# A change to a kernel

A Trainium2 kernel in Tile. Each change is traced through the code before it is run; then its result is given, and at the end why.

## The inputs

The reference program's inputs, by name, type and shape:

~~~text
L0_attn_input_tensor: float32 [8, 512, 256]
L0_attn_ln_gamma: float32 [256]
L0_attn_ln_beta: float32 [256]
L0_attn_W_in: float32 [256, 1160]
L0_attn_b_in: float32 [1160]
L0_attn_A_log: float32 [8]
L0_attn_D_skip: float32 [8]
L0_attn_dt_bias: float32 [8]
L0_attn_W_out: float32 [512, 256]
L0_attn_b_out: float32 [256]
L0_ffn_Wq: float32 [256, 256]
L0_ffn_bq: float32 [256]
L0_ffn_Wk: float32 [256, 256]
L0_ffn_bk: float32 [256]
L0_ffn_Wv: float32 [256, 256]
L0_ffn_bv: float32 [256]
L0_ffn_Wo: float32 [256, 256]
L0_ffn_bo: float32 [256]
L0_ffn_router_w: float32 [256, 1]
L0_ffn_router_b: float32 [1]
L0_ffn_W1: float32 [4, 256, 1024]
L0_ffn_b1: float32 [4, 1024]
L0_ffn_W2: float32 [4, 1024, 256]
L0_ffn_b2: float32 [4, 256]
L0_ffn_ln1_g: float32 [256]
L0_ffn_ln1_b: float32 [256]
L0_ffn_ln2_g: float32 [256]
L0_ffn_ln2_b: float32 [256]
~~~

## The kernel

This version passes the check below. Parts that the changes do not touch are left out, as marked.

~~~python
from contextlib import ExitStack
import concourse.bass as bass
import concourse.tile as tile
from concourse import mybir
from concourse.masks import make_identity, make_upper_triangular, make_lower_triangular
from concourse._compat import with_exitstack
F32 = mybir.dt.float32
FR = mybir.dt.float32r
BF = mybir.dt.bfloat16
I32 = mybir.dt.int32
AF = mybir.ActivationFunctionType
ALU = mybir.AluOpType
AX = mybir.AxisListType
P = 128
DM = 256
KD = DM // P
BATCH = 8
SEQ = 512
NC = SEQ // P
INNER = 512
STATE = 64
MH = 8
MHD = INNER // MH
PROJ = 2 * INNER + 2 * STATE + MH
AH = 16
AD = DM // AH
SLOT = 32
NG = AH * SLOT // P
GH = P // SLOT
NE = 4
DFF = 1024
NF = DFF // P
EPS = 1e-5
R_GAM = 0
R_BET = 2
R_BQ = 4
R_BK = 6
R_BV = 8
R_BIN = 10
R_ALL = 19
@with_exitstack
def mamba_attention_experts(ctx: ExitStack, tc: tile.TileContext, x, ln_g, ln_b, W_in, b_in, A_log, D_skip, dt_bias, W_out,
                            b_out, Wq, bq, Wk, bk, Wv, bv, Wo, bo, router_w, router_b, W1, b1, W2, b2, ln1_g, ln1_b, ln2_g,
                            ln2_b, out):
    nc = tc.nc
    PSUM = bass.MemoryType.PSUM
    cp = ctx.enter_context(tc.tile_pool(name="const", bufs=1))
    small = ctx.enter_context(tc.tile_pool(name="small", bufs=3))
    def const(shape, name, dtype=F32, pool=cp):
        return pool.tile(shape, dtype, tag=name, name=name)
    xv = x.rearrange("b (c p) d -> b p c d", p=P)
    ov = out.rearrange("b (c p) d -> b p c d", p=P)
    orow = out.rearrange("b s d -> (b s) d")
    NT = BATCH * NC + NE - 1
    ystack = ExitStack()
    yp = ystack.enter_context(tc.tile_pool(name="ypool", bufs=1, side="right"))
    Y = [const([P, NC, DM + 1], f"y{b}", pool=yp) for b in range(BATCH)]
    KEY = const([P, BATCH * NC], "KEY")
    ROW = const([P, BATCH * NC], "ROW", I32)
    TE, TE1, TE2, TE3 = (const([1, NT], f"TE{i}", I32) for i in range(4))
    drs = ctx.enter_context(tc.tile_pool(name="d_sorted", bufs=1, space=bass.MemoryType.DRAM))
    SX = drs.tile([NT * P, DM + 1], F32, tag="SX", name="SX")
    def Yx(b):
        return Y[b][:, :, 0:DM]
    ident = const([P, P], "ident")
    make_identity(nc, ident)
    mhalf = const([P, NC], "mhalf")
    nc.gpsimd.memset(mhalf, -0.5)
    col = const([P, R_ALL], "col")
    def bcast(vec, n, name, pool=cp):
        t = const([P, n], name, pool=pool)
        nc.scalar.dma_start(out=t, in_=vec.partition_broadcast(P))
        return t
    g1_bc = bcast(ln1_g, DM, "g1_bc")
    b1_bc = bcast(ln1_b, DM, "b1_bc")
    g2_bc = bcast(ln2_g, DM, "g2_bc")
    rb_bc = bcast(router_b, 1, "rb_bc")
    rw_bc = bcast(router_w.rearrange("d o -> (d o)"), DM, "rw_bc")
    def over_tiles(t):
        return t[:, None, :].to_broadcast([P, NC, DM])
    def moments(src, tag):
        st = small.tile([P, NC, 6], F32, tag="bn_st", name=f"st_{tag}")
        mv = small.tile([P, NC, 2], F32, tag="bn_mv", name=f"mv_{tag}")
        for c in range(NC):
            nc.vector.bn_stats(st[:, c, :], src[:, c, :])
            nc.vector.bn_aggr(mv[:, c, :], st[:, c, :])
        ve = small.tile([P, NC], F32, tag="bn_ve", name=f"ve_{tag}")
        nc.vector.tensor_scalar(ve, mv[:, :, 1], EPS, None, ALU.add)
        rstd = small.tile([P, NC], F32, tag="bn_rs", name=f"rs_{tag}")
        nc.gpsimd.tensor_tensor(rstd, ve, mhalf, ALU.pow)
        return mv, rstd
    def normalize(dst, src, tag):
        mv, rstd = moments(src, tag)
        for c in range(NC):
            nc.vector.tensor_scalar(dst[:, c, :], src[:, c, :], mv[:, c, 0:1], rstd[:, c : c + 1], ALU.subtract, ALU.mult)
    MV = const([P, BATCH, NC, 2], "MV")
# ... lines 97 to 130 stand in the diff
                    r, h, l = raw[:, k, us], hi[:, k, us], lo[:, k, us]
                    if by_head:
                        r = r.rearrange("p (h e) -> p h e", e=AD)
                        h, l = (t.rearrange("p (e h) -> p h e", e=AD) for t in (h, l))
# ... lines 135 to 170 stand in the diff
            nc.vector.scalar_tensor_tensor(dtl[:, k, :], dtw[:, k, :], g, dth[:, k, :], ALU.mult, ALU.subtract)
        SQ = [[const([P, 8, SEQ], f"sq{i}{hf}", BF, pool=wp) for hf in range(2)] for i in range(2)]
        SK = [[const([P, 8, SEQ], f"sk{i}{hf}", BF, pool=wp) for hf in range(2)] for i in range(2)]
        for i in range(2):
            for hf in range(2):
# ... lines 176 to 182 stand in the diff
        for b in range(BATCH):
            nc.gpsimd.iota(Y[b][:, :, DM : DM + 1].bitcast(I32), pattern=[[P, NC], [1, 1]], base=b * SEQ, channel_multiplier=1)
        Vw = [const([P, NC, AH, SLOT], f"Vw{i}", pool=wp) for i in range(2)]
        for v in Vw:
            nc.gpsimd.memset(v, 1.0)
# ... lines 188 to 195 stand in the diff
                    nc.vector.bn_aggr(MV[:, b, c, :], bn[:, c, :])
                ve = small.tile([P, NC], F32, tag="bn_ve", name=f"ve_x{b}")
                nc.vector.tensor_scalar(ve, MV[:, b, :, 1], EPS, None, ALU.add)
                nc.gpsimd.tensor_tensor(RS[:, b, :], ve, mhalf, ALU.pow)
                v2 = small.tile([P, NC], F32, tag="bn_v2", name=f"v2_{b}")
                nc.vector.tensor_tensor(v2, RS[:, b, :], RS[:, b, :], ALU.mult)
                nc.vector.tensor_tensor(v2, v2, MV[:, b, :, 1], ALU.mult)
                nc.vector.tensor_scalar(v2, v2, EPS, None, ALU.add)
# ... lines 204 to 210 stand in the diff
                ps = bank(ps_m, f"ps_t{b}_{k}")
                for c in range(NC):
                    nc.tensor.transpose(ps[:, c * P : (c + 1) * P], Y[b][:, c, k * P : (k + 1) * P], ident)
                hi, lo = st["x"][k]
                nc.scalar.copy(hi, ps)
                nc.vector.tensor_tensor(lo, ps, hi, ALU.subtract)
                if k == KD - 1:
                    nc.gpsimd.tensor_tensor(Yx(b), Yx(b), over_tiles(bo_bc), ALU.add)
            def project(i, hf):
                wh, wl = (Wq2, Wk2)[i]
                ps = bank(ps_m, f"ps_p{b}_{i}_{hf}")
                n = 0
                for k in range(KD):
                    for w, x in ((wh, 0), (wl, 0), (wh, 1)):
# ... lines 225 to 232 stand in the diff
                nc.gpsimd.tensor_tensor(parts[:, 2, :], rest, parts[:, 1, :], ALU.subtract)
                nc.sync.dma_start(out=st["D"][i][:, hf * P : (hf + 1) * P, :].rearrange("x p n -> p x n"), in_=parts)
            def values(cc):
                ps = bank(ps_m, f"ps_v{b}_{cc}")
                for c in range(2):
                    cs = slice((2 * cc + c) * P, (2 * cc + c + 1) * P)
                    n = 0
                    for k in range(KD):
                        for x, w in ((0, 0), (0, 1), (1, 0)):
                            nc.tensor.matmul(ps[:, c * DM : (c + 1) * DM], st["x"][k][x][:, cs], Wv2[w][:, k, :], start=n == 0, stop=n == 3 * KD - 1)
                            n += 1
                nc.scalar.copy(Vw[b % 2][:, 2 * cc : 2 * cc + 2, :, 0:AD], ps.rearrange("p (c h e) -> p c h e", c=2, e=AD))
            def steps():
                ps = bank(ps_m, f"ps_dt{b}")
                for c in range(NC):
                    n = 0
                    for k in range(KD):
                        for x, w in ((0, dth), (0, dtl), (1, dth)):
                            nc.tensor.matmul(ps[:, c * MH : (c + 1) * MH], st["x"][k][x][:, c * P : (c + 1) * P], w[:, k, :],
                                             start=n == 0, stop=n == 3 * KD - 1)
                            n += 1
                d = DTL[:, b * NC : (b + 1) * NC, :]
                nc.vector.tensor_tensor(d, ps[:, 0 : NC * MH].rearrange("p (c h) -> p c h", h=MH),
                                        R2[:, b, :, None].to_broadcast([P, NC, MH]), ALU.mult)
                nc.vector.tensor_tensor(d, d, dtb[:, None, :].to_broadcast([P, NC, MH]), ALU.add)
            def spread(i, hf):
                S = (SQ, SK)[i][b % 2][hf]
                D = st["D"][i][:, hf * P : (hf + 1) * P, :].rearrange("x (e h) n -> x e (h n)", e=AD)
# ... lines 261 to 263 left out
                else:
                    for r, n, x in ((0, 3, 0), (3, 2, 1), (5, 1, 2)):
                        src = D[x : x + 1].to_broadcast([n, AD, 8 * SEQ]) if n > 1 else D[x]
                        nc.sync.dma_start(out=S[16 * r : 16 * (r + n), :, :].rearrange("p h n -> p (h n)"), in_=src)
            return {"norm": norm, "turn": turn, "project": project, "values": values, "steps": steps, "spread": spread}
        def maxima(b):
            mx = [two.tile([P, NC, 8], F32, tag=f"mx{hf}", name=f"mx{b}_{hf}") for hf in range(2)]
            def unit(n):
                h, c = n // 4, n % 4
                ps = bank(ps_a, f"sa{b}_{n}")
                nc.tensor.matmul(ps, SQ[b % 2][h // 8][0:96, h % 8, c * P : (c + 1) * P], SK[b % 2][h // 8][0:96, h % 8, :],
                                 start=True, stop=True)
                nc.vector.tensor_reduce(mx[h // 8][:, c, h % 8 : h % 8 + 1], ps, AX.X, ALU.max, negate=True)
            def finish(hf):
                mp = two.tile([P, NC, 3, 8], BF, tag="mp", name=f"mp{b}_{hf}")
                rest = two.tile([P, NC, 8], F32, tag="mr", name=f"mr{b}_{hf}")
                nc.vector.tensor_copy(mp[:, :, 0, :], mx[hf])
                nc.vector.tensor_tensor(rest, mx[hf], mp[:, :, 0, :], ALU.subtract)
                nc.vector.tensor_copy(mp[:, :, 1, :], rest)
                nc.vector.tensor_tensor(mp[:, :, 2, :], rest, mp[:, :, 1, :], ALU.subtract)
                ps = ps_m.tile([P, 2, 512], BF, tag="bank", name=f"ps_mx{b}_{hf}")
                for c in range(NC):
                    nc.tensor.transpose(ps[0:24, 0, c * P : (c + 1) * P], mp[:, c, :, :].rearrange("p x h -> p (x h)"), identb)
                mt = two.tile([24, SEQ], BF, tag="mt", name=f"mt{b}_{hf}")
                nc.scalar.copy(mt, ps[0:24, 0, :])
                nc.sync.dma_start(out=SQ[b % 2][hf][96:99, :, :], in_=mt)
            return unit, finish
        def outputs(b):
            st = {"N": dr.tile([GH, 2, AD, NG, SEQ], F32, tag="N", name=f"N{b}"), "R": dr.tile([AH, SEQ], F32, tag="R", name=f"R{b}")}
            def scores(g, c):
                ee = three.tile([P, GH, SEQ], F32, tag="ee", name=f"ee{b}_{g}_{c}")
                steps = []
                for j in range(GH):
                    def one_head(j=j):
                        h = 4 * g + j
                        ps = bank(ps_b, f"sb{b}_{g}_{c}_{j}")
                        nc.tensor.matmul(ps, SK[b % 2][h // 8][0:99, h % 8, c * P : (c + 1) * P], SQ[b % 2][h // 8][0:99, h % 8, :],
                                         start=True, stop=True)
                        nc.scalar.activation(ee[:, j, :], ps, AF.Exp)
                    steps.append(one_head)
                return ee, steps
            def av(g, c, ee):
                if c == 0:
                    st["acc"] = bank(ps_v, f"ps_av{b}_{g}")
                acc = st["acc"]
                for j in range(GH):
                    nc.tensor.matmul(acc[j * SLOT : (j + 1) * SLOT, :], Vw[b % 2][:, c, 4 * g + j, :], ee[:, j, :],
                                     start=c == 0, stop=c == NC - 1)
                if c == NC - 1:
                    U = two.tile([P, SEQ], F32, tag="U", name=f"U{b}_{g}")
                    nc.scalar.copy(U, acc)
                    nc.sync.dma_start(out=st["N"].rearrange("j s e g n -> (j s e) g n")[:, g, :], in_=U)
            def divide():
                N, R = st["N"], st["R"]
                st["a"] = one.tile([P, KD, SEQ], F32, tag="at", name=f"at{b}")
                for s in range(2):
                    nc.sync.dma_start(out=st["a"][64 * s : 64 * s + 64, :, :], in_=N[:, 0, :, 2 * s : 2 * s + 2, :])
                den = two.tile([P, 64], F32, tag="den", name=f"den{b}")
                nc.sync.dma_start(out=den, in_=N[:, 1, 0, :, :].rearrange("j g (x n) -> j g x n", x=8))
                nc.vector.reciprocal(den, den)
                nc.sync.dma_start(out=R.rearrange("h (x n) -> (h x) n", x=8), in_=den)
                rb = one.tile([P, KD, SEQ], F32, tag="rb", name=f"rb{b}")
                for s in range(2):
                    for j in range(GH):
                        nc.sync.dma_start(out=rb[64 * s + 16 * j : 64 * s + 16 * j + 16, :, :],
                                          in_=R[4 * j + 2 * s : 4 * j + 2 * s + 2, :].partition_broadcast(16))
                for k in range(KD):
                    nc.gpsimd.tensor_tensor(st["a"][:, k, :], st["a"][:, k, :], rb[:, k, :], ALU.mult)
            def out_proj(cc):
                ps = bank(ps_m, f"ps_wo{b}_{cc}")
                for c in range(2):
                    cs = slice((2 * cc + c) * P, (2 * cc + c + 1) * P)
                    for k in range(KD):
                        nc.tensor.matmul(ps[:, c * DM : (c + 1) * DM], st["a"][:, k, cs], Wo_sb[:, k, :], start=k == 0, stop=k == KD - 1)
                y = Yx(b)[:, 2 * cc : 2 * cc + 2, :]
                nc.vector.tensor_tensor(y, y, ps.rearrange("p (c d) -> p c d", c=2), ALU.add)
            def norm():
# ... lines 341 to 428 stand in the diff
        key = KEY
        nc.vector.tensor_scalar(key, key, rb_bc[:, 0:1], None, ALU.add)
        ki, kf, up = rt([P, N], "ki", I32), rt([P, N], "kf"), rt([P, N], "up")
        nc.vector.tensor_copy(ki, key)
        nc.vector.tensor_copy(kf, ki)
        nc.vector.tensor_tensor(up, kf, key, ALU.is_gt)
        nc.vector.tensor_tensor(kf, kf, up, ALU.subtract)
        nc.vector.tensor_copy(ki, kf)
        nc.vector.tensor_scalar(ki, ki, NE - 1, None, ALU.bitwise_and)
        nc.vector.tensor_copy(kf, ki)
        oh = rt([P, NE, N], "oh")
        for e in range(NE):
            nc.vector.tensor_scalar(oh[:, e, :], kf, float(e), None, ALU.is_equal)
        below = rt([P, P], "below")
        make_upper_triangular(nc, below, val=1.0, diag=False)
        ones = rt([P, P], "ones")
        nc.gpsimd.memset(ones, 1.0)
        ps = ps_r.tile([P, 2 * P], F32, tag="rank", name="ps_rank")
# ... lines 447 to 453 left out
        for i in range(5):
            d, nxt = 1 << i, sums[i % 2]
            nc.vector.tensor_copy(nxt[:, :, 0:d], cur[:, :, 0:d])
            nc.vector.tensor_tensor(nxt[:, :, d:N], cur[:, :, d:N], cur[:, :, 0 : N - d], ALU.add)
            cur = nxt
        ti, tf, base = rt([P, NE], "ti", I32), rt([P, NE], "tf"), rt([P, NE + 1], "base")
        nc.vector.tensor_scalar(tf, cur[:, :, N - 1], float(P - 1), None, ALU.add)
# ... lines 461 to 464 left out
        for e in range(NE):
            nc.vector.tensor_tensor(base[:, e + 1 : e + 2], base[:, e : e + 1], tf[:, e : e + 1], ALU.add)
        row = rt([P, NE, N], "row")
        nc.vector.tensor_tensor(row, cur, count, ALU.subtract)
        nc.vector.tensor_tensor(row, row, ps[:, 0:P].rearrange("p (e t) -> p e t", e=NE), ALU.add)
        nc.vector.scalar_tensor_tensor(row, base[:, 0:NE, None].to_broadcast([P, NE, N]), float(P), row, ALU.mult, ALU.add)
        nc.vector.tensor_tensor(row, row, oh, ALU.mult)
        rowf = rt([P, N], "rowf")
        nc.vector.tensor_tensor(row[:, 0:2, :], row[:, 0:2, :], row[:, 2:4, :], ALU.add)
        nc.vector.tensor_tensor(rowf, row[:, 0, :], row[:, 1, :], ALU.add)
        nc.vector.tensor_copy(ROW, rowf)
        it, te, ge = rt([1, NT], "it"), rt([1, NT], "te"), rt([1, NT], "ge")
        nc.gpsimd.iota(TE, pattern=[[1, NT]], base=0, channel_multiplier=0)
        nc.vector.tensor_copy(it, TE)
        nc.vector.tensor_scalar(te, it, base[0:1, 1:2], None, ALU.is_ge)
        for e in (2, 3):
            nc.vector.tensor_scalar(ge, it, base[0:1, e : e + 1], None, ALU.is_ge)
            nc.vector.tensor_tensor(te, te, ge, ALU.add)
        nc.vector.tensor_copy(TE, te)
        nc.vector.tensor_scalar(TE2, te, float(DM), None, ALU.mult)
        nc.vector.tensor_scalar(TE1, te, float(DFF), None, ALU.mult)
        nc.vector.tensor_scalar(TE3, te, float(DFF * KD), None, ALU.mult)
        for b in range(BATCH):
            for c in range(NC):
                t = b * NC + c
# ... lines 490 to 549 stand in the diff
        NW = PROJ - MH
        NTL = NW // P
        raw = const([P, KD, NW], "W_raw", pool=one)
        nc.sync.dma_start(out=raw, in_=W_in.rearrange("(k p) n -> p k n", p=P)[:, :, 0:NW])
        W_out_sb = const([P, INNER // P, DM], "W_out_sb", pool=wp)
        nc.sync.dma_start(out=W_out_sb, in_=W_out.rearrange("(k p) n -> p k n", p=P))
# ... lines 556 to 562 stand in the diff
            nc.vector.scalar_tensor_tensor(Wl[:, k, :], raw[:, k, :], g, Wh[:, k, :], ALU.mult, ALU.subtract)
        ps = bank(ps_mm, "ps_bias")
        for t in range(NTL):
            for k in range(KD):
                nc.tensor.matmul(ps[:, t : t + 1], raw[:, k, t * P : (t + 1) * P], col[:, R_BET + k : R_BET + k + 1],
                                 start=k == 0, stop=k == KD - 1)
        bias = const([P, NTL], "bias", pool=wp)
        nc.vector.tensor_tensor(bias, ps[:, 0:NTL], col[:, R_BIN : R_BIN + NTL], ALU.add)
        TN = BATCH * NC
        mean, r1 = MV.rearrange("p b c t -> p (b c) t")[:, :, 0], RS.rearrange("p b c -> p (b c)")
        r12, s1, s2 = (const([P, TN], s, pool=wp) for s in ("r12", "s1", "s2"))
        nc.vector.tensor_tensor(r12, r1, R2.rearrange("p b c -> p (b c)"), ALU.mult)
        nc.vector.tensor_scalar(s1, r1, 1.0, None, ALU.add)
        nc.vector.tensor_tensor(s2, r1, mean, ALU.mult)
        KE = 82
        neg = const([64, 64], "neg", pool=one)
        make_lower_triangular(nc, neg, val=-1e30, diag=False)
        d16 = const([P, MH], "d16", pool=one)
        nc.vector.tensor_tensor(d16, ident[:, 64:72], ident[:, 72:80], ALU.add)
        ER = [const([P, MH, 64], f"ER{i}", FR, pool=wp) for i in range(6)]
        sel = const([P, 1], "sel", pool=one)
        nc.vector.tensor_tensor(sel, ident[:, 80:81], ident[:, 81:82], ALU.add)
        LE = [const([P, NC, 2, P], f"LE{i}", FR, pool=wp) for i in range(2)]
        SL = [const([P, NC, 2, STATE], f"SL{i}", pool=wp) for i in range(2)]
        for t in ER:
            nc.vector.tensor_copy(t[64:128], d16[64:128, :, None].to_broadcast([64, MH, 64]))
            nc.vector.tensor_copy(t[0:64], neg[:, None, :].to_broadcast([64, MH, 64]))
        for t in LE:
            nc.vector.tensor_copy(t.rearrange("p c u s -> p (c u s)"), sel.to_broadcast([P, NC * 2 * P]))
            for c in range(NC):
                nc.vector.tensor_copy(t[0:64, c, 0, 0:64], ident[0:64, 0:64])
                nc.vector.tensor_copy(t[0:64, c, 1, 64:128], ident[0:64, 0:64])
        for t in SL:
            for c in range(NC):
                nc.gpsimd.tensor_copy(t[64:128, c, 0, :], ident[64:128, 64:128])
                nc.gpsimd.tensor_copy(t[0:64, c, 1, :], ident[0:64, 0:64])
        D_bc = bcast(D_skip, MH, "D_bc", one)
        dcol = const([P, 4], "dcol", pool=wp)
        for u in range(2):
            nc.vector.tensor_copy(dcol[64 * u : 64 * u + 64, :], D_bc[64 * u : 64 * u + 64, u::2])
        st = {b: {} for b in range(BATCH)}
        def load(b):
            s = st[b]
            xt = two.tile([P, NC, DM], F32, tag="x", name=f"x{b}")
            nc.sync.dma_start(out=xt, in_=xv[b])
            s["xh"] = one.tile([P, NC, DM], F32, tag="xh", name=f"xh{b}")
            s["xr"] = two.tile([P, NC, DM], F32, tag="xr", name=f"xr{b}")
            for c in range(NC):
                t = b * NC + c
                nc.vector.tensor_scalar(s["xh"][:, c, :], xt[:, c, :], mean[:, t : t + 1], r12[:, t : t + 1], ALU.subtract, ALU.mult)
                nc.vector.tensor_scalar(s["xr"][:, c, :], xt[:, c, :], s1[:, t : t + 1], s2[:, t : t + 1], ALU.mult, ALU.subtract)
            nc.gpsimd.tensor_tensor(s["xr"], s["xr"], over_tiles(ob_bc), ALU.add)
            src = DLOG[1].rearrange("x (t h) s -> x h t s", h=MH)[:, :, b * NC : (b + 1) * NC, :]
            for x in range(2):
                for u in range(2):
                    us = slice(64 * u, 64 * u + 64)
                    nc.sync.dma_start(out=LE[b % 2][64 + 8 * x : 72 + 8 * x, :, u, us].bitcast(F32), in_=src[x, :, :, us])
        def turn(b, k):
            s = st[b]
            ps = bank(ps_mm, f"ps_u{b}_{k}")
            for c in range(NC):
                nc.tensor.transpose(ps[:, c * P : (c + 1) * P], s["xh"][:, c, k * P : (k + 1) * P], ident)
            hi, lo = (one.tile([P, SEQ], FR, tag=f"u{i}{k}", name=f"u{i}{k}_{b}") for i in "hl")
            nc.scalar.copy(hi, ps)
            nc.vector.tensor_tensor(lo, ps, hi, ALU.subtract)
            s["u", k] = hi, lo
        def project(b, t):
            s = st[b]
            ps = bank(ps_mm, f"ps_p{b}_{t}")
            i = 0
            for k in range(KD):
                hi, lo = s["u", k]
                for w, u in ((Wh, hi), (Wl, hi), (Wh, lo)):
# ... lines 636 to 638 left out
            if t < 4:
                if t == 0:
                    s["z"] = two.tile([P, 4, SEQ], F32, tag="z", name=f"z{b}")
                nc.scalar.activation(s["z"][:, t, :], ps, AF.Identity, bias=bc)
            elif t < 8:
                if t == 4:
                    s["xs"] = two.tile([P, 4, SEQ], F32, tag="xs", name=f"xs{b}")
# ... lines 646 to 660 left out
        def xtok(b, c):
# ... lines 662 to 669 left out
            s["xd", c] = two.tile([P, 4, P], F32, tag="xd", name=f"xd{b}_{c}")
            nc.gpsimd.tensor_tensor(s["xd", c], s["xs"][:, :, c * P : (c + 1) * P],
                                    dcol[:, :, None].to_broadcast([P, 4, P]), ALU.mult)
        cnt = [0]
        def decay(b, i):
# ... lines 675 to 692 left out
        def step(b, i):
# ... lines 694 to 696 left out
            xh, mm, ed = s["XH", i], s["m", i], s["ed", i]
# ... lines 698 to 750 left out
    with ExitStack() as p2:
        wp = p2.enter_context(tc.tile_pool(name="w2", bufs=1, reuse_waits='tile'))
        two = p2.enter_context(tc.tile_pool(name="e_two", bufs=2, reuse_waits='tile'))
        three = p2.enter_context(tc.tile_pool(name="e_three", bufs=3, reuse_waits='tile'))
        ps_h = p2.enter_context(tc.tile_pool(name="ps_h", bufs=3, reuse_waits='tile', space=PSUM))
        ps_y = p2.enter_context(tc.tile_pool(name="ps_y", bufs=2, reuse_waits='tile', space=PSUM))
        ps_t = p2.enter_context(tc.tile_pool(name="ps_t", bufs=3, reuse_waits='tile', space=PSUM))
        def bank(pool, name):
            return pool.tile([P, 512], F32, tag="bank", name=name)
        def split_weights(name, view, rows):
            hi = const([P, NE, rows * (DFF * KD // rows)], f"{name}_h", FR, pool=wp)
            lo = const([P, NE, rows * (DFF * KD // rows)], f"{name}_l", FR, pool=wp)
            for e in range(NE):
                raw = two.tile([P, DFF * KD], F32, tag="raw", name=f"{name}_raw{e}")
# ... lines 765 to 776 left out
        def load(t):
# ... lines 778 to 782 left out
            xh = two.tile([P, DM], FR, tag="xh", name=f"xh{t}")
            xl = two.tile([P, DM], FR, tag="xl", name=f"xl{t}")
# ... lines 785 to 801 left out
        def turn(t, h):
            hh = two.tile([P, DFF], FR, tag="hh", name=f"hh{t}")
            hl = two.tile([P, DFF], FR, tag="hl", name=f"hl{t}")
# ... lines 805 to 813 left out
        def second(t, xs, hh, hl, off):
# ... lines 815 to 825 left out
            st = small.tile([P, 6], F32, tag="e_st", name=f"st_e{t}")
# ... lines 827 to 837 left out
        xs, xh, xl = load(0)
        h, off = first(0, xs, xh, xl)
        for t in range(NT):
            if t + 1 < NT:
                nxt = load(t + 1)
            hh, hl = turn(t, h)
# ... lines 844 to 853 left out
def kernel(**inputs):
# ... lines 855 to 858 left out
    arrays, args = {}, []
    for name in _INS:
        a = _np.ascontiguousarray(inputs[name])
        arrays[f"in_{name}_dram"] = a
        args.append(nc.dram_tensor(f"in_{name}_dram", a.shape, mybir.dt.from_np(a.dtype), kind="ExternalInput").ap())
    for i, (shape, dtype) in enumerate(_OUTS):
        dt = mybir.dt.from_np(_np.dtype(dtype))
        args.append(nc.dram_tensor(f"out_{i}_dram", shape, dt, kind="ExternalOutput").ap())
# ... lines 867 to 871 left out
~~~

## The check

Each version is built for the chip and then run in the instruction-level simulator with its race detector on. The run must end, and the outputs must be finite and agree with the reference within bounds. A version can fail by a data race, a semaphore race, a deadlock, NaN or inf, wrong values, a read of memory that it has not written, or a refusal by the build. The simulator fills memory that was never written with NaN and refuses most reads of bytes that still belong to an earlier tile. Tile gives a tile its slot at its first write; tiles of one tag take their slots in the order in which the code first writes them, while other ready work may be reordered; a deadlock over slots is found when the kernel is built. The race detector takes semaphore waits and drains, with what follows from them, as order. Queue order serves between TensorE's matmuls and transposes, except in the row-tile case below; on another engine it does not order a compute instruction's write after an earlier compute instruction's read, whatever the distance. It also counts as data races, when nothing orders them, two engines on one PSUM bank and 32-partition quadrant, reads included; two matmuls from different row tiles of one tiling mode into one bank and quadrant; and two Pool instructions in which different Q7 cores both read or both write the same 16 partitions, the cores being counted from each operand's start partition. A wait on an engine's compute instruction covers its earlier compute instructions. Most reads of SBUF or PSUM bytes last written under another tensor's name are refused, padding included.

## Change 1, to the kernel above

~~~diff
--- before.py
+++ after.py
@@ -97,34 +97,34 @@
     RS = const([P, BATCH, NC], "RS")
     R2 = const([P, BATCH, NC], "R2")
     DTL = const([P, BATCH * NC, MH], "DTL")
+    DLOG = [drs.tile([2, BATCH * NC * MH, P], F32, tag=f"DLOG{i}", name=f"DLOG{i}") for i in range(2)]
     with ExitStack() as p1:
-        wp = p1.enter_context(tc.tile_pool(name="aw", bufs=1))
+        ew = p1.enter_context(tc.tile_pool(name="a_ew", bufs=1))
+        eone = p1.enter_context(tc.tile_pool(name="a_eone", bufs=1))
+        etwo = p1.enter_context(tc.tile_pool(name="a_etwo", bufs=2))
+        wp = p1.enter_context(tc.tile_pool(name="a_w", bufs=1))
         one = p1.enter_context(tc.tile_pool(name="a_one", bufs=1))
         two = p1.enter_context(tc.tile_pool(name="a_two", bufs=2))
         three = p1.enter_context(tc.tile_pool(name="a_three", bufs=3))
         dr = p1.enter_context(tc.tile_pool(name="a_dram", bufs=2, space=bass.MemoryType.DRAM))
-        ps_a = p1.enter_context(tc.tile_pool(name="ps_a", bufs=2, space=PSUM))
+        ps_a = p1.enter_context(tc.tile_pool(name="ps_a", bufs=3, space=PSUM))
         ps_b = p1.enter_context(tc.tile_pool(name="ps_b", bufs=2, space=PSUM))
-        ps_v = p1.enter_context(tc.tile_pool(name="ps_v", bufs=2, space=PSUM))
+        ps_v = p1.enter_context(tc.tile_pool(name="ps_v", bufs=1, space=PSUM))
         ps_m = p1.enter_context(tc.tile_pool(name="ps_m", bufs=2, space=PSUM))
         def bank(pool, name):
             return pool.tile([P, 512], F32, tag="bank", name=name)
-        rows = two.tile([R_ALL, P], F32, tag="k1", name="rows")
-        nc.gpsimd.memset(rows, 0.0)
-        nc.scalar.dma_start(out=rows[R_GAM : R_GAM + KD, :], in_=ln_g.rearrange("(k p) -> k p", p=P))
-        nc.scalar.dma_start(out=rows[R_BET : R_BET + KD, :], in_=ln_b.rearrange("(k p) -> k p", p=P))
-        nc.scalar.dma_start(out=rows[R_BIN : R_BIN + PROJ // P, :], in_=b_in[0 : PROJ - MH].rearrange("(k p) -> k p", p=P))
-        for r0, vec in ((R_BQ, bq), (R_BK, bk)):
-            for k in range(KD):
-                nc.scalar.dma_start(out=rows[r0 + k : r0 + k + 1, :],
-                                    in_=vec[k * P : (k + 1) * P].rearrange("(h e) -> e h", e=AD))
-        nc.scalar.dma_start(out=rows[R_BV : R_BV + KD, :].rearrange("k (s x) -> k s x", s=2),
-                            in_=bv.rearrange("(s k x) -> k s x", s=2, k=KD))
-        def split_weight(w, name, scale=1.0, by_head=False):
-            raw = two.tile([P, KD, DM], F32, tag="raw", name=f"raw_{name}")
+        def load_x(b):
+            t = etwo.tile([P, NC, DM], F32, tag="x", name=f"x{b}")
+            nc.sync.dma_start(out=t, in_=xv[b])
+            return t
+        first_x = load_x(0)
+        def raw_weight(w, name):
+            raw = etwo.tile([P, KD, DM], F32, tag="raw", name=f"raw_{name}")
             nc.sync.dma_start(out=raw, in_=w.rearrange("(k p) n -> p k n", p=P))
-            hi = const([P, KD, DM], f"{name}_h", FR, pool=wp)
-            lo = const([P, KD, DM], f"{name}_l", FR, pool=wp)
+            return raw
+        def split_weight(raw, name, scale=1.0, by_head=False):
+            hi = const([P, KD, DM], f"{name}_h", FR, pool=ew)
+            lo = const([P, KD, DM], f"{name}_l", FR, pool=ew)
             for k in range(KD):
                 for u in range(2):
                     us = slice(u * P, (u + 1) * P)
@@ -135,36 +135,48 @@
                     nc.scalar.activation(h, r, AF.Copy, scale=scale)
                     nc.vector.scalar_tensor_tensor(l, r, scale, h, ALU.mult, ALU.subtract)
             return hi, lo
-        Wq2 = split_weight(Wq, "Wq", AD**-0.5, True)
-        Wk2 = split_weight(Wk, "Wk", 1.0, True)
-        Wv2 = split_weight(Wv, "Wv")
+        raw_q, raw_k = raw_weight(Wq, "Wq"), raw_weight(Wk, "Wk")
+        rows = const([R_ALL, P], "rows", pool=ew)
+        for r0, vec in ((R_BQ, bq), (R_BK, bk)):
+            for k in range(KD):
+                nc.scalar.dma_start(out=rows[r0 + k : r0 + k + 1, :],
+                                    in_=vec[k * P : (k + 1) * P].rearrange("(h e) -> e h", e=AD))
+        nc.scalar.dma_start(out=rows[R_GAM : R_GAM + KD, :], in_=ln_g.rearrange("(k p) -> k p", p=P))
+        nc.scalar.dma_start(out=rows[R_BET : R_BET + KD, :], in_=ln_b.rearrange("(k p) -> k p", p=P))
+        nc.scalar.dma_start(out=rows[R_BIN : R_BIN + PROJ // P, :], in_=b_in[0 : PROJ - MH].rearrange("(k p) -> k p", p=P))
+        nc.scalar.dma_start(out=rows[R_BV : R_BV + KD, :].rearrange("k (s x) -> k s x", s=2),
+                            in_=bv.rearrange("(s k x) -> k s x", s=2, k=KD))
+        ps = bank(ps_m, "ps_col")
+        nc.tensor.transpose(ps[:, 0:R_ALL], rows, ident[0:R_ALL, 0:R_ALL])
+        nc.vector.tensor_copy(col, ps[:, 0:R_ALL])
+        nc.vector.tensor_scalar(col[:, R_BQ : R_BQ + KD], col[:, R_BQ : R_BQ + KD], AD**-0.5, None, ALU.mult)
+        Wq2 = split_weight(raw_q, "Wq", AD**-0.5, True)
+        Wk2 = split_weight(raw_k, "Wk", 1.0, True)
+        Wv2 = split_weight(raw_weight(Wv, "Wv"), "Wv")
         Wo_sb = const([P, KD, DM], "Wo_sb", pool=wp)
         Wo_v = Wo.rearrange("(s k j e) n -> s j e k n", s=2, k=KD, j=GH)
         for s in range(2):
             nc.sync.dma_start(out=Wo_sb[64 * s : 64 * s + 64, :, :], in_=Wo_v[s])
         bo_bc = bcast(bo, DM, "bo_bc", wp)
-        dtw = const([P, KD, MH], "dtw", pool=wp)
+        dtw = const([P, KD, MH], "dtw", pool=ew)
         nc.sync.dma_start(out=dtw, in_=W_in.rearrange("(k p) n -> p k n", p=P)[:, :, PROJ - MH : PROJ])
-        dtb = bcast(b_in[PROJ - MH : PROJ], MH, "dtb", wp)
-        dtb2 = bcast(dt_bias, MH, "dtb2", wp)
-        ps = bank(ps_m, "ps_col")
-        nc.tensor.transpose(ps[:, 0:R_ALL], rows, ident[0:R_ALL, 0:R_ALL])
-        nc.vector.tensor_copy(col, ps[:, 0:R_ALL])
-        nc.vector.tensor_scalar(col[:, R_BQ : R_BQ + KD], col[:, R_BQ : R_BQ + KD], AD**-0.5, None, ALU.mult)
-        bvr = two.tile([P, KD, P], F32, tag="raw", name="bvr")
+        dtb = bcast(b_in[PROJ - MH : PROJ], MH, "dtb", ew)
+        dtb2 = bcast(dt_bias, MH, "dtb2", ew)
+        A_bc = bcast(A_log, MH, "A_bc", ew)
+        bvr = etwo.tile([P, KD, P], F32, tag="raw", name="bvr")
         nc.vector.tensor_copy(bvr, col[:, R_BV : R_BV + KD, None].to_broadcast([P, KD, P]))
         ps = bank(ps_m, "ps_bo")
         for k in range(KD):
             nc.tensor.matmul(ps[:, 0:DM], bvr[:, k, :], Wo_sb[:, k, :], start=k == 0, stop=k == KD - 1)
         nc.vector.tensor_tensor(bo_bc, bo_bc, ps[:, 0:DM], ALU.add)
-        dtr = two.tile([P, KD, P], F32, tag="raw", name="dtr")
+        dtr = etwo.tile([P, KD, P], F32, tag="raw", name="dtr")
         nc.vector.tensor_copy(dtr, col[:, R_BET : R_BET + KD, None].to_broadcast([P, KD, P]))
         ps = bank(ps_m, "ps_dtb")
         for k in range(KD):
             nc.tensor.matmul(ps[:, 0:MH], dtr[:, k, :], dtw[:, k, :], start=k == 0, stop=k == KD - 1)
         nc.vector.tensor_tensor(dtb, dtb, dtb2, ALU.add)
         nc.vector.tensor_tensor(dtb, dtb, ps[:, 0:MH], ALU.add)
-        dth, dtl = (const([P, KD, MH], f"dt{s}", FR, pool=wp) for s in "hl")
+        dth, dtl = (const([P, KD, MH], f"dt{s}", FR, pool=ew) for s in "hl")
         for k in range(KD):
             g = col[:, R_GAM + k : R_GAM + k + 1]
             nc.scalar.activation(dth[:, k, :], dtw[:, k, :], AF.Copy, scale=g)
@@ -176,7 +188,7 @@
                 nc.gpsimd.memset(SK[i][hf][96:128, :, :], 1.0)
         identb = const([P, P], "identb", BF, pool=wp)
         nc.vector.tensor_copy(identb, ident)
-        zrow = const([P, DM + 1], "zrow", pool=wp)
+        zrow = etwo.tile([P, DM + 1], F32, tag="raw", name="zrow")
         nc.gpsimd.memset(zrow, 0.0)
         nc.gpsimd.memset(zrow[:, DM : DM + 1].bitcast(I32), 1 << 20)
         nc.sync.dma_start(out=SX.rearrange("(t p) d -> p t d", p=P), in_=zrow[:, None, :].to_broadcast([P, NT, DM + 1]))
@@ -188,8 +200,7 @@
         def prepare(b):
             st = {}
             def norm():
-                x = two.tile([P, NC, DM], F32, tag="x", name=f"x{b}")
-                nc.sync.dma_start(out=x, in_=xv[b])
+                x = load_x(b) if b else first_x
                 bn = small.tile([P, NC, 6], F32, tag="bn_st", name=f"st_x{b}")
                 for c in range(NC):
                     nc.vector.bn_stats(bn[:, c, :], x[:, c, :])
@@ -204,7 +215,7 @@
                 nc.gpsimd.tensor_tensor(R2[:, b, :], v2, mhalf, ALU.pow)
                 for c in range(NC):
                     nc.vector.tensor_scalar(Yx(b)[:, c, :], x[:, c, :], MV[:, b, c, 0:1], RS[:, b, c : c + 1], ALU.subtract, ALU.mult)
-                st["x"] = [(one.tile([P, SEQ], FR, tag=f"xh{k}", name=f"xh{b}_{k}"), one.tile([P, SEQ], FR, tag=f"xl{k}", name=f"xl{b}_{k}"))
+                st["x"] = [(eone.tile([P, SEQ], FR, tag=f"xh{k}", name=f"xh{b}_{k}"), eone.tile([P, SEQ], FR, tag=f"xl{k}", name=f"xl{b}_{k}"))
                            for k in range(KD)]
                 st["D"] = [dr.tile([3, DM, SEQ], BF, tag=f"D{i}", name=f"D{b}_{i}") for i in range(2)]
             def turn(k):
@@ -225,8 +236,8 @@
                         nc.tensor.matmul(ps, w[:, k, hf * P : (hf + 1) * P], st["x"][k][x], start=n == 0, stop=n == 3 * KD - 1)
                         n += 1
                 r = (R_BQ, R_BK)[i] + hf
-                parts = two.tile([P, 3, SEQ], BF, tag="qp", name=f"qp{b}_{i}_{hf}")
-                rest = two.tile([P, SEQ], F32, tag="qr", name=f"qr{b}_{i}_{hf}")
+                parts = etwo.tile([P, 3, SEQ], BF, tag="qp", name=f"qp{b}_{i}_{hf}")
+                rest = etwo.tile([P, SEQ], F32, tag="qr", name=f"qr{b}_{i}_{hf}")
                 nc.scalar.activation(parts[:, 0, :], ps, AF.Identity, bias=col[:, r : r + 1])
                 nc.vector.scalar_tensor_tensor(rest, ps, col[:, r : r + 1], parts[:, 0, :], ALU.add, ALU.subtract)
                 nc.scalar.copy(parts[:, 1, :], rest)
@@ -341,88 +352,110 @@
                 normalize(Yx(b), Yx(b), f"a{b}")
                 nc.gpsimd.tensor_tensor(Yx(b), Yx(b), over_tiles(g1_bc), ALU.mult)
                 nc.gpsimd.tensor_tensor(Yx(b), Yx(b), over_tiles(b1_bc), ALU.add)
-                prod = two.tile([P, DM], F32, tag="raw", name=f"prod{b}")
+                prod = one.tile([P, DM], F32, tag="prod", name=f"prod{b}")
                 for c in range(NC):
                     nc.vector.scalar_tensor_tensor(prod, Yx(b)[:, c, :], 1.0, rw_bc, ALU.mult, ALU.mult,
                                                    accum_out=KEY[:, b * NC + c : b * NC + c + 1])
             return {"scores": scores, "av": av, "divide": divide, "out_proj": out_proj, "norm": norm}
-        def run_prepare(b, which):
-            p = PREP[b]
-            if which == 0:
-                p["norm"]()
-            elif which in (1, 2):
-                p["turn"](which - 1)
-            elif which in (3, 4, 5, 6):
-                i, hf = ((0, 0), (1, 0), (0, 1), (1, 1))[which - 3]
-                p["project"](i, hf)
-            elif which in (7, 8):
-                p["values"](which - 7)
-                if which == 8:
-                    p["steps"]()
-            elif which in (9, 10):
+        def decays():
+            TM = BATCH * NC * MH
+            nc.scalar.activation(A_bc, A_bc, AF.Exp)
+            nc.vector.tensor_scalar(A_bc, A_bc, -1.0, None, ALU.mult)
+            triU = etwo.tile([P, P], F32, tag="raw", name="triU")
+            make_upper_triangular(nc, triU, val=1.0, diag=True)
+            nc.gpsimd.memset(triU[0:64, 64:128], 0.0)
+            xd = DTL.rearrange("p t h -> p (t h)")
+            pair = [etwo.tile([P, NC, TM], F32, tag="x", name=f"decay{i}") for i in range(2)]
+            n, e, u, d = (pair[0][:, i, :] for i in range(4))
+            m, ln, a = (pair[1][:, i, :] for i in range(3))
+            nc.vector.scalar_tensor_tensor(n, xd, -1.0, xd, ALU.mult, ALU.min)
+            nc.scalar.activation(e, n, AF.Exp)
+            nc.vector.tensor_scalar(u, e, 1.0, None, ALU.add)
+            nc.vector.tensor_scalar(d, u, -1.0, None, ALU.add)
+            nc.vector.tensor_scalar(m, d, 0.0, None, ALU.is_equal)
+            nc.scalar.activation(ln, u, AF.Ln)
+            nc.vector.tensor_tensor(ln, ln, m, ALU.add)
+            nc.vector.tensor_tensor(d, d, m, ALU.add)
+            nc.vector.reciprocal(d, d)
+            nc.vector.tensor_tensor(ln, ln, d, ALU.mult)
+            nc.vector.tensor_tensor(ln, ln, e, ALU.mult)
+            nc.vector.scalar_tensor_tensor(u, xd, 0.0, ln, ALU.max, ALU.add)
+            nc.vector.tensor_tensor(a.rearrange("p (t h) -> p t h", h=MH), u.rearrange("p (t h) -> p t h", h=MH),
+                                    A_bc[:, None, :].to_broadcast([P, BATCH * NC, MH]), ALU.mult)
+            nc.vector.tensor_scalar(u, u, 1e-38, None, ALU.max)
+            nc.scalar.activation(ln, u, AF.Ln)
+            parts = [etwo.tile([P, 2, 2, P], FR, tag="qp", name=f"dpart{i}") for i in range(2)]
+            for g in range(2):
+                gs = slice(g * P, (g + 1) * P)
+                ps = bank(ps_m, f"ps_d{g}")
+                nc.tensor.matmul(ps[:, 0:P], a[:, gs], triU, start=True, stop=True)
+                nc.tensor.transpose(ps[:, P : 2 * P], ln[:, gs], ident)
+                own = etwo.tile([P, 2, P], F32, tag="qr", name=f"own{g}")
+                nc.vector.tensor_copy(own[:, 0, :], ps[:, 0:P])
+                nc.vector.tensor_tensor(own[:, 1, :], ps[:, P : 2 * P], own[:, 0, :], ALU.subtract)
                 for i in range(2):
-                    p["spread"](i, which - 9)
-        PREP = {b: prepare(b) for b in range(BATCH)}
-        OUTP = {}
-        for which in range(11):
-            run_prepare(0, which)
-        for which in range(7):
-            run_prepare(1, which)
-        unit, finish = maxima(0)
-        for n in range(64):
-            unit(n)
-            if n == 31:
-                finish(0)
-        finish(1)
-        for which in range(9, 11):
-            run_prepare(1, which)
-        for which in range(7, 9):
-            run_prepare(1, which)
+                    nc.scalar.copy(parts[i][:, 0, g, :], own[:, i, :])
+                    nc.vector.tensor_tensor(parts[i][:, 1, g, :], own[:, i, :], parts[i][:, 0, g, :], ALU.subtract)
+            for i in range(2):
+                for x in range(2):
+                    nc.sync.dma_start(out=DLOG[i][x].rearrange("(g r) t -> r g t", g=2), in_=parts[i][:, x, :, :].bitcast(F32))
+        made = {}
+        def part(make, b):
+            if (make, b) not in made:
+                made[make, b] = make(b)
+            return made[make, b]
+        NGR = BATCH * NG
+        LAG = 3
+        todo = {}
+        def at(s, f, *args):
+            todo.setdefault(max(s, -LAG), []).append(lambda: f(*args))
         for b in range(BATCH):
-            o = OUTP[b] = outputs(b)
-            unit, finish = maxima(b + 1) if b + 1 < BATCH else (None, None)
-            todo = {}
-            if b + 2 < BATCH:
-                for which in range(7):
-                    todo.setdefault(1 + which, []).append(lambda w=which: run_prepare(b + 2, w))
-                todo.setdefault(8, []).append(lambda: run_prepare(b + 2, 9))
-                todo.setdefault(16, []).append(lambda: run_prepare(b + 2, 10))
-                for w in (7, 8):
-                    todo.setdefault(16, []).append(lambda w=w: run_prepare(b + 2, w))
-            if b:
-                po = OUTP[b - 1]
-                todo.setdefault(0, []).append(po["divide"])
-                todo.setdefault(9, []).append(lambda: po["out_proj"](0))
-                todo.setdefault(10, []).append(lambda: po["out_proj"](1))
-                todo.setdefault(11, []).append(po["norm"])
-            prev = None
-            for i in range(16):
-                for f in todo.get(i, []):
-                    f()
-                g, c = i // 4, i % 4
-                ee, steps = o["scores"](g, c)
+            s0 = NG * b
+            p, o = ({n: (lambda *a, m=m, b=b, n=n: part(m, b)[n](*a)) for n in names} for m, names in (
+                (prepare, ("norm", "turn", "project", "values", "steps", "spread")), (outputs, ("divide", "out_proj", "norm"))))
+            at(s0 - 8, p["norm"])
+            at(s0 - 8, p["turn"], 0)
+            at(s0 - 8, p["turn"], 1)
+            at(s0 - 7, p["project"], 0, 0)
+            at(s0 - 7, p["project"], 1, 0)
+            at(s0 - 6, p["spread"], 0, 0)
+            at(s0 - 6, p["spread"], 1, 0)
+            at(s0 - 6, p["project"], 0, 1)
+            at(s0 - 6, p["project"], 1, 1)
+            at(s0 - 3, p["values"], 0)
+            at(s0 - 4, p["spread"], 0, 1)
+            at(s0 - 4, p["spread"], 1, 1)
+            at(s0 - 3, p["values"], 1)
+            at(s0 - 3, p["steps"])
+            if b == BATCH - 1:
+                at(s0 - 2, decays)
+            at(s0 + 5, o["divide"])
+            at(s0 + 6, o["out_proj"], 0)
+            at(s0 + 7, o["out_proj"], 1)
+            at(s0 + 7, o["norm"])
+        prev = None
+        for s in range(-LAG, NGR + 4):
+            for f in todo.get(s, []):
+                f()
+            ag = s + LAG
+            for c in range(NC):
+                if 0 <= s < NGR:
+                    ee, steps = part(outputs, s // NG)["scores"](s % NG, c)
                 for j in range(GH):
-                    steps[j]()
-                    if unit is not None:
-                        unit(4 * i + j)
+                    if 0 <= s < NGR:
+                        steps[j]()
+                    if ag < NGR:
+                        part(maxima, ag // NG)[0](16 * (ag % NG) + 4 * c + j)
                 if prev is not None:
-                    o["av"](*prev)
-                prev = (g, c, ee)
-                if unit is not None and i == 7:
-                    finish(0)
-            o["av"](*prev)
-            if unit is not None:
-                finish(1)
-            for f in todo.get(16, []):
-                f()
-        o = OUTP[BATCH - 1]
-        o["divide"]()
-        o["out_proj"](0)
-        o["out_proj"](1)
-        o["norm"]()
+                    part(outputs, prev[0])["av"](*prev[1:])
+                    prev = None
+                if 0 <= s < NGR:
+                    prev = (s // NG, s % NG, c, ee)
+            if ag < NGR and ag % 2:
+                part(maxima, ag // NG)[1]((ag % NG) // 2)
     with ExitStack() as pr:
-        rp = pr.enter_context(tc.tile_pool(name="route", bufs=1))
-        ps_r = pr.enter_context(tc.tile_pool(name="ps_r", bufs=1, space=PSUM))
+        rp = pr.enter_context(tc.tile_pool(name="route", bufs=1, side="right", reuse_waits="tile"))
+        ps_r = pr.enter_context(tc.tile_pool(name="ps_r", bufs=1, space=PSUM, side="right", reuse_waits="tile"))
         N = BATCH * NC
         def rt(shape, name, dtype=F32):
             return const(shape, f"r_{name}", dtype, pool=rp)
@@ -490,60 +523,12 @@
                 nc.gpsimd.indirect_dma_start(out=SX[:, :], out_offset=bass.IndirectOffsetOnAxis(ap=ROW[:, t : t + 1], axis=0),
                                              in_=Y[b][:, c, :], in_offset=None)
     ystack.close()
-    drl = ctx.enter_context(tc.tile_pool(name="d_decay", bufs=1, space=bass.MemoryType.DRAM))
-    DLOG = [drl.tile([2, BATCH * NC * MH, P], F32, tag=f"DLOG{i}", name=f"DLOG{i}") for i in range(2)]
-    with ExitStack() as pd:
-        dp = pd.enter_context(tc.tile_pool(name="decay", bufs=1, reuse_waits="tile"))
-        ps_d = pd.enter_context(tc.tile_pool(name="ps_d", bufs=2, space=PSUM, reuse_waits="tile"))
-        TM = BATCH * NC * MH
-        def dtile(name, dtype=F32, shape=None):
-            return const(shape or [P, TM], f"d_{name}", dtype, pool=dp)
-        A_bc = bcast(A_log, MH, "A_bc", dp)
-        nc.scalar.activation(A_bc, A_bc, AF.Exp)
-        nc.vector.tensor_scalar(A_bc, A_bc, -1.0, None, ALU.mult)
-        triU = dtile("triU", shape=[P, P])
-        make_upper_triangular(nc, triU, val=1.0, diag=True)
-        nc.gpsimd.memset(triU[0:64, 64:128], 0.0)
-        xd = DTL.rearrange("p t h -> p (t h)")
-        n, e, u, d, m, ln = (dtile(s) for s in ("n", "e", "u", "d", "m", "ln"))
-        nc.vector.scalar_tensor_tensor(n, xd, -1.0, xd, ALU.mult, ALU.min)
-        nc.scalar.activation(e, n, AF.Exp)
-        nc.vector.tensor_scalar(u, e, 1.0, None, ALU.add)
-        nc.vector.tensor_scalar(d, u, -1.0, None, ALU.add)
-        nc.vector.tensor_scalar(m, d, 0.0, None, ALU.is_equal)
-        nc.scalar.activation(ln, u, AF.Ln)
-        nc.vector.tensor_tensor(ln, ln, m, ALU.add)
-        nc.vector.tensor_tensor(d, d, m, ALU.add)
-        nc.vector.reciprocal(d, d)
-        nc.vector.tensor_tensor(ln, ln, d, ALU.mult)
-        nc.vector.tensor_tensor(ln, ln, e, ALU.mult)
-        nc.vector.scalar_tensor_tensor(u, xd, 0.0, ln, ALU.max, ALU.add)
-        a = dtile("a")
-        nc.vector.tensor_tensor(a.rearrange("p (t h) -> p t h", h=MH), u.rearrange("p (t h) -> p t h", h=MH),
-                                A_bc[:, None, :].to_broadcast([P, BATCH * NC, MH]), ALU.mult)
-        nc.vector.tensor_scalar(u, u, 1e-38, None, ALU.max)
-        nc.scalar.activation(ln, u, AF.Ln)
-        parts = [dtile(f"part{i}", FR, [P, 2, 2, P]) for i in range(2)]
-        for g in range(2):
-            gs = slice(g * P, (g + 1) * P)
-            ps = ps_d.tile([P, 2, P], F32, tag="d", name=f"ps_d{g}")
-            nc.tensor.matmul(ps[:, 0, :], a[:, gs], triU, start=True, stop=True)
-            nc.tensor.transpose(ps[:, 1, :], ln[:, gs], ident)
-            own = dtile(f"own{g}", shape=[P, 2, P])
-            nc.vector.tensor_copy(own[:, 0, :], ps[:, 0, :])
-            nc.vector.tensor_tensor(own[:, 1, :], ps[:, 1, :], own[:, 0, :], ALU.subtract)
-            for i in range(2):
-                nc.scalar.copy(parts[i][:, 0, g, :], own[:, i, :])
-                nc.vector.tensor_tensor(parts[i][:, 1, g, :], own[:, i, :], parts[i][:, 0, g, :], ALU.subtract)
-        for i in range(2):
-            for x in range(2):
-                nc.sync.dma_start(out=DLOG[i][x].rearrange("(g r) t -> r g t", g=2), in_=parts[i][:, x, :, :].bitcast(F32))
     with ExitStack() as p1:
         def sb(name, bufs):
             return p1.enter_context(tc.tile_pool(name=name, bufs=bufs, reuse_waits="tile"))
         def psum(name, bufs):
             return p1.enter_context(tc.tile_pool(name=name, bufs=bufs, space=PSUM, reuse_waits="tile"))
-        wp, one, two, three, five = sb("b_w", 1), sb("b_one", 1), sb("b_two", 2), sb("b_three", 3), sb("b_five", 5)
+        ew, one, wp, two, three, five = sb("b_ew", 1), sb("b_one", 1), sb("b_w", 1), sb("b_two", 2), sb("b_three", 3), sb("b_five", 5)
         ps_mm, ps_e, ps_g, ps_y, ps_s = psum("ps_mm", 3), psum("ps_e", 2), psum("ps_g", 1), psum("ps_y", 1), psum("ps_s", 1)
         def bank(pool, name):
             return pool.tile([P, 512], F32, tag="bank", name=name)
@@ -556,7 +541,7 @@
         ob_bc = bcast(b_out, DM, "ob_bc", wp)
         l2_bc = bcast(ln2_b, DM, "l2_bc", one)
         nc.vector.tensor_tensor(ob_bc, ob_bc, l2_bc, ALU.add)
-        Wh, Wl = (const([P, KD, NW], f"W_in_{s}", FR, pool=wp) for s in "hl")
+        Wh, Wl = (const([P, KD, NW], f"W_in_{s}", FR, pool=ew) for s in "hl")
         for k in range(KD):
             g = col[:, R_GAM + k : R_GAM + k + 1]
             nc.scalar.activation(Wh[:, k, :], raw[:, k, :], AF.Copy, scale=g)
~~~

### Trace

1. The hunks, in order.
 - Setup: `DLOG` moves into `drs`. Phase-1 pools become `ew`, `eone`, `etwo`, `wp`, `one`, `two`, `three`. PSUM becomes ps_a 3, ps_b 2, ps_v 1, ps_m 2.
 - `rows` loses its memset and moves to `ew`. `load_x`, `raw_weight` and a new `split_weight` signature appear. The `ps_col` transpose moves up.
 - `dtw`, `dtb`, `dtb2`, `dth`, `dtl` and the new `A_bc` live in `ew`. `bvr`, `dtr` and `zrow` use `etwo` tag `raw`.
 - `norm` uses `first_x` or `load_x(b)`. `xh{k}`/`xl{k}` are in `eone`; `qp`/`qr` are in `etwo`.
 - `prod` gets its own tag. `decays()` replaces the later decay block, using tags `x`, `raw`, `qp`, `qr` and ps_m.
 - The driver becomes a group-indexed schedule with `at` and `LAG = 3`.
 - Route pools go to the right side. The old decay block is removed. Phase B gains `b_ew`, which holds `Wh`, `Wl`.

2. `rows` without a memset: does any row stay unwritten before `nc.tensor.transpose(ps[:, 0:R_ALL], rows, ...)`? GAM writes 0-1, BET 2-3, BQ 4-5, BK 6-7, BV 8-9. BIN writes `PROJ // P` rows, with PROJ = 1024 + 128 + 8 = 1160, so 9 rows: 10-18. That is 19 = `R_ALL`. The source `b_in[0 : PROJ - MH]` has 1152 = 9 * 128 values. The BV write, `bv.rearrange("(s k x) -> k s x", s=2, k=KD)`, has x = 64 and fills 128 columns. Closed.

3. PSUM: 3 + 2 + 1 + 2 = 8 banks, all that exist. `ps_v` with one buffer: `ps_av{b}_{g}` is released by `nc.scalar.copy(U, acc)`, which needs only `two` tag `U`, and that in turn drains by a DMA. No cycle there.

4. Tag `raw` (2 slots of 512 F32): order raw_q, raw_k, raw_Wv, bvr, dtr, zrow, triU. raw_Wv is written after `split_weight(raw_q, ...)` has been traced, so its predecessor's readers do not come later. `zrow` is 257 words, within 512. Closed.

5. SBUF growth: `prod` adds 1024 bytes per partition and A_bc a few dozen. `zrow` gives back its own 1028-byte place, and `rows` goes from two slots to one. The sum does not grow visibly, so no full total is needed.

6. The new schedule, by hand. `NG` = 512 / 128 = 4, `NGR` = 32, and s runs from -3. For batch b, s0 = 4b, and `at` clamps to -3.
 - b = 0: everything up to `steps` lands at -3, in the order norm, turns, project, spread, project, values 0, spread, values 1, steps.
 - b = 1 (s0 = 4): norm, turns and the first projects land at -3, after b = 0's entries. spread hf0 and the other projects are at -2, spread hf1 at 0, values and steps at 1.
 - b = 2 (s0 = 8): norm and turns at 0; projects at 1 and 2; values and steps at 5.
 - b = 3 (s0 = 12): norm and turns at 4.
 - b = 7 (s0 = 28): norm at 20, steps at 25, decays at 26.

7. SQ/SK reuse: spread(b, 0) is at 4b-6. The last hf0 scores of b-2 are at 4(b-2)+1 = 4b-7. spread(b, 1) is at 4b-4, and the last hf1 scores of b-2 are at 4b-5. Maxima run with ag = s + 3, so hf0 of b is read from s = 4b-3 and hf1 from 4b-1, both after the spreads. `finish(0)` is at 4b-2 and scores start at 4b; `finish(1)` is at the end of s = 4b and its first reader is g = 2 at 4b+2. Closed.

8. Vw reuse: values(b) is at 4b-3. The last av of b-2 is deferred from s = 4b-5, c = 3 to s = 4b-4, c = 0. Closed.

9. `xh{k}`/`xl{k}`: does the one slot in `eone` survive the new order? The pool is `tc.tile_pool(name="a_eone", bufs=1)`. The writer is turn: `nc.scalar.copy(hi, ps)` and `nc.vector.tensor_tensor(lo, ps, hi, ALU.subtract)`. The readers are project, values and steps of the same batch. turn(b) is at s0-8 = 4b-8. values(b-1) and steps(b-1) are at 4(b-1)-3 = 4b-7. So turn of the next batch is traced one group before the last readers of the previous one. For b = 0 to 1 the clamp hides this: values(0) is appended before norm(1). For b = 2, turn(2, 0) is at s = 0, and values(1, 0), values(1, 1), steps(1) are at s = 1.

10. Could the scheduler simply pull values(1) ahead of the copy into xh2_0? Its operands are ready, but its output is `bank(ps_m, "ps_v1_0")`, and ps_m has 2 slots with the one tag `bank`. First writes of that tag around here, in code order, are: ps_t2_0 and ps_t2_1 (turns at s = 0), ps_mx0_1 (`finish(1)` at ag = 3, end of s = 0), then ps_v1_0. ps_v1_0 may not take a slot before those three.

11. The wait chain:
 - ps_t2_0 is released only after `nc.scalar.copy(hi, ps)` and the subtract have read it.
 - That copy is the first write of xh2_0, which needs the only slot of tag `xh0`, held by xh1_0.
 - xh1_0 is released only after values(1, 0), values(1, 1) and steps(1) have read it; they use `st["x"][k][x]`.
 - values(1, 0) needs ps_v1_0, which is behind ps_t2_0, ps_t2_1 and ps_mx0_1 in a two-slot tag.
 - ps_t2_1 is held in the same way by xh1_1.
 Each link waits on the next and the last on the first. The transposes themselves read only Y[2] and `ident`, so they fill both banks and stop there. Withholding them would not help, because ps_v1_0 still comes after them.

12. Does the old driver show the same crossing? There, `run_prepare(b + 2, w)` for 7 and 8 (values, steps) runs at todo 16, before the following iteration's norm of b+3; at start-up, batch 1's values run before batch 2's norm. So xh's readers all preceded the next turn. The crossing is new, from the pair -8 and -3, whose gap of 5 exceeds the batch spacing of 4.

13. Remaining places. `decays`: `pair` tiles are [P, 4, 256], the `x` shape; four views of the first and three of the second are all in range. DTL's last writer is steps(7) at 25, before 26. dpart is 2048 bytes in the 3072-byte `qp` slot, own is 1024 bytes in the 2048-byte `qr` slot. `ps_d` takes F32 output in one bank, with the transpose in columns 128-255; both write disjoint columns and nothing accumulates. The float32r halves go out by `bitcast(F32)`, so no DMA cast arises. No separate fault there.

14. Weighing: the cycle of step 11 is fixed by tag order and slot counts, so it is met on every schedule, and slot deadlocks are found when the kernel is built, before any simulated access. Nothing else traced fails earlier. The forecast is a deadlock over the `eone` x-tiles and the ps_m banks, first at turn(2) against values(1).

Verdict before the run: it deadlocks (chance of passing: 4 in 100).

### Result

The version deadlocked.

~~~text
DeadlockException: Deadlock detected!
Tile x6_3564 (needed by I-3565, InstDMACopy from kernel.py::118) is waiting for a slot of tag 'x' of pool 'a_etwo' (bufs=2); all of that tag's slots are held by x4_2096, x5_2830.
Tile xh2_0_713 (needed by I-724, InstTensorCopy from kernel.py::226) is waiting for a slot of tag 'xh0' of pool 'a_eone' (bufs=1); all of that tag's slots are held by xh1_0_441.
Tile xh2_1_715 (needed by I-731, InstTensorCopy from kernel.py::226) is waiting for a slot of tag 'xh1' of pool 'a_eone' (bufs=1); all of that tag's slots are held by xh1_1_443.
Tile ps_mx0_1_855 (needed by I-856, InstMatmult from kernel.py::297) is waiting for a slot of tag 'bank' of pool 'ps_m' (bufs=2); all of that tag's slots are held by ps_t2_0_719, ps_t2_1_726.
Tile mp1_1_1528 (needed by I-1530, InstTensorCopy from kernel.py::291) is waiting for a slot of tag 'mp' of pool 'a_two' (bufs=2); all of that tag's slots are held by mp0_1_849, mp1_0_1222.
If the tiles on a line above must be live at the same time, raise bufs= for their tag or give some of them another tag.
  line 852, in kernel: with tile.TileContext(nc, schedule_with_timeline_sim=True) as tc:
~~~

## Trying a fix

Steps 9 to 11 found it: xh2_0 and xh2_1 wait for xh1_0 and xh1_1, while ps_t2_0 and ps_t2_1 fill ps_m before ps_mx0_1 and the values. Turns must follow the previous values and steps; moving values to s0 - 4 instead would overwrite Vw before the deferred av.

~~~diff
--- before.py
+++ after.py
@@ -414,7 +414,7 @@
             p, o = ({n: (lambda *a, m=m, b=b, n=n: part(m, b)[n](*a)) for n in names} for m, names in (
                 (prepare, ("norm", "turn", "project", "values", "steps", "spread")), (outputs, ("divide", "out_proj", "norm"))))
-            at(s0 - 8, p["norm"])
-            at(s0 - 8, p["turn"], 0)
-            at(s0 - 8, p["turn"], 1)
+            at(s0 - 7, p["norm"])
+            at(s0 - 7, p["turn"], 0)
+            at(s0 - 7, p["turn"], 1)
             at(s0 - 7, p["project"], 0, 0)
             at(s0 - 7, p["project"], 1, 0)
~~~

values(b-1) and steps(b-1) stand at 4b - 7. They are appended before batch b's entries, so both turns now follow every reader of the single x-tile slots and still precede their projects. No tile or buffer is added, and the spreads, Vw and SQ keep their order. The wait of x6 looks like a consequence of the cycle. A fault in decays or the moved route pools, which the build could not yet show, remains the risk. Chance of passing: 85 in 100.

The patched version passed the check.

The passing run confirms that the cycle is gone and that neither `decays` nor the moved route pools fail the check; the patched version was not run on a chip. The patch cures the fault for the check. From batch 2 on, it gives up one group of lead for `norm` and both turns; the clamp keeps batches 0 and 1 where they were. `norm` writes no `eone` tile, so its move looks unneeded. `bufs=2` on `a_eone` is not another place as it stands: at 8 KiB more per partition, the pools open in phase 1 would pass the about 208 KiB that a partition has.

## Why change 1 failed

The rule that decides is the check's own: tiles of one tag are first written in code order. A single-slot tile whose last reader needs a bank queued behind banks that the next batch has filled, and can drain only into that same slot, can then never be released. Before the change, one batch's `values` and `steps` stood in the code ahead of the next batch's turns, at start-up as well as in the loop.

On a chip. The build stops while the instructions are being ordered, so no program exists and nothing reaches a chip.

The trace in hindsight. The forecast was right. Steps 9 to 11 decided it, and they hold: the crossing of turn(2) with values(1), one `eone` slot per tag and two `ps_m` banks.

The result settles the doubt raised in step 10, whether the scheduler could pull values(1) ahead. The patched version keeps the lines behind the closings of steps 2, 4, 7, 8 and 13, and its passing run agrees with them. The trace did not name the waits on tags `x` and `mp`, which are likely consequences.

To carry over. When a software pipeline is rescheduled by per-batch offsets, compare for each tag the place of a tile's first write with that of the last reader of the tile whose slot it must take. If the write comes first, check whether that reader needs, directly or through other tiles, a slot or a value that comes free only after that write.
